# A change to a kernel

A Trainium2 kernel in raw Bass. Each change is traced through the code before it is run; then its result is given, and at the end why.

## The inputs

From the reference program:

~~~python
kernel_name = 'mk_gnn_resnorm_d4_gnn_r32_1ccc1c'
~~~

The reference program's inputs, by name, type and shape:

~~~text
x: float32 [3125, 64]
src: int32 [100000]
dst: int32 [100000]
edge_attr_2: float32 [100000, 2]
edge_attr_64: float32 [100000, 64]
L0_gnn_Wq: float32 [64, 64]
L0_gnn_bq: float32 [64]
L0_gnn_Wk: float32 [64, 64]
L0_gnn_bk: float32 [64]
L0_gnn_We: float32 [64, 64]
L0_gnn_be: float32 [64]
L0_gnn_Wv: float32 [64, 64]
L0_gnn_bv: float32 [64]
L2_gnn_attn_w: float32 [128]
L3_gnn_W_fc: float32 [64, 64]
L3_gnn_W_attn: float32 [1, 386]
L3_gnn_W_edge: float32 [2, 2]
L3_gnn_W_e2n: float32 [64, 2]
L3_gnn_W_m1: float32 [64, 64]
L3_gnn_W_m2: float32 [64, 64]
~~~

## The kernel

This version passes the check below. Parts that the changes do not touch are left out, as marked.

~~~python
import numpy as np
import concourse.bass as bass
from concourse import mybir
from contextlib import ExitStack, nullcontext
fp32, i32, u8 = mybir.dt.float32, mybir.dt.int32, mybir.dt.uint8
i8 = mybir.dt.int8
bf16, fp16, fp8 = mybir.dt.bfloat16, mybir.dt.float16, mybir.dt.float8e4
ALU, ACT, AX = mybir.AluOpType, mybir.ActivationFunctionType, mybir.AxisListType
P = 128
N, D, E = 3125, 64, 100000
H, DH = 4, 16
NT = -(-N // P)
NP = NT * P
# ... lines 14 to 18 left out
W = 64
# ... lines 20 to 31 left out
TL = G * C
UT = 16
TW = 6
QT, QW = 4, 20
UW = 88
# ... lines 37 to 40 left out
SLOTS = 7
# ... lines 42 to 44 left out
EA_AT = 96
# ... lines 46 to 54 left out
EPS = 1e-5
RT = 7
# ... lines 57 to 60 left out
def build(nc, x, src, dst, edge_attr_2, edge_attr_64, Wq, bq, Wk, bk, We, be, Wv, bv,
          attn_w, W_fc, W_attn, W_edge, W_e2n, W_m1, W_m2, out):
    ctx = ExitStack()
    with ctx:
        def sb(name, shape, dt=fp32):
            return ctx.enter_context(nc.sbuf_tensor(name, shape, dt))
        def sem(name):
            return ctx.enter_context(nc.semaphore(name))
        def dram(name, shape, dt=fp32):
            return nc.dram_tensor(name, shape, dt, kind="Internal").ap()
        def short_sem(name):
            return nc.alloc_semaphore(name=name)
        def bc(ap, axis, n):
            ap = ap.unsqueeze(axis)
            shape = list(ap.shape)
            shape[axis] = n
            return ap.to_broadcast(shape)
# ... lines 78 to 85 left out
        ident = sb("ident", [P, P])
# ... lines 87 to 98 left out
        xrow = sb("xrow", [P, NT, D])
        acc = sb("acc", [P, NP + W])
# ... lines 101 to 114 left out
        rows, tmp, total, qt = carve((NT, D + 4), (NT, D), (NT, D), (NT, D))
        kv, ea = carve((RS, C, 2 * D), (RS, C * D))
        stat = sb("stat", [P, 4, NT])
# ... lines 118 to 139 left out
        bank = [ctx.enter_context(nc.psum_tensor(f"bank{i}", [P, 512], fp32)) for i in range(8)]
# ... lines 141 to 198 left out
        with nc.Block() as block:
            @block.gpsimd
            def _(pool):
                nc.gpsimd.memset(ident[:, :], 0.0).then_inc(s_const, 1)
                nc.gpsimd.iota(iota_i[:, :], pattern=[[1, KC]], base=0, channel_multiplier=0).then_inc(s_const, 1)
                pool.wait_ge(s_const, 2)
                nc.gpsimd.affine_select(out=ident[:, :], in_=ident[:, :], compare_op=ALU.not_equal, fill=1.0,
                                        base=0, pattern=[[-1, P]], channel_multiplier=1).then_inc(s_const, 1)
                nc.gpsimd.memset(count_i[:, free_at:by_pool], 0)
            @block.sync
            def _(sp):
# ... lines 210 to 231 left out
                by_tile = "(t p) f -> p t f"
# ... lines 233 to 237 left out
            def _(act):
# ... lines 239 to 255 left out
                for k, ts in enumerate(MM0):
                    act.wait_ge(s_done, k + 1)
                    ps = bank[5 + k % 2][:, 0:len(ts) * 3 * D].rearrange("p (t n) -> p t n", n=3 * D)
                    nc.scalar.activation(tab[:, ts[0]:ts[-1] + 1, :], ps[:, :, 0:2 * D], ACT.Copy)
                    nc.scalar.activation(qt[:, ts[0]:ts[-1] + 1, :], ps[:, :, 2 * D:3 * D], ACT.Copy).then_inc(s_taken, 1)
                by_tile = "(t p) f -> p t f"
# ... lines 262 to 408 left out
        def project(tag, cols, K, rhs, evacuate, row_rep=None, beside=(lambda eng: None,) * 3):
# ... lines 410 to 416 left out
            with nc.Block() as block:
# ... lines 418 to 440 left out
                def _(act):
                    beside[1](act)
                    for k, ts in enumerate(groups):
                        act.wait_ge(turned, T + k + 1)
                        nc.scalar.activation(xT[0:D, ts[0] * P:(ts[-1] + 1) * P], bank[k % 2][0:D, 0:len(ts) * P], ACT.Copy).then_inc(copied, 1)
                    if row_rep is not None:
                        for k, (a, b) in enumerate(chunks):
                            act.wait_ge(arow, A + k + 1)
                            nc.scalar.activation(ad_row[:, a:b], bank[4 + k % 2][:, 0:b - a], ACT.Copy).then_inc(arow_out, 1)
                @block.vector
                def _(dve):
                    beside[2](dve)
                    for k, ts in enumerate(mms):
                        dve.wait_ge(done, M + k + 1)
                        ps = bank[2 + k % 2][:, 0:len(ts) * cols].rearrange("p (t n) -> p t n", n=cols)
                        evacuate(ts[0], ts[-1] + 1, ps).then_inc(taken, 1)
                    if row_rep is not None:
                        nc.vector.memset(ad_row[:, NP:NP + W], 0.0)
        def store_table(tag, pairs, way=lambda eng: nullcontext(), beside=None):
            stored = sem(f"{tag}_stored")
            with nc.Block() as block:
                @block.sync
                def _(sp):
                    with way(sp):
                        for t, view in pairs:
                            sp.dma_start(t, view).then_inc(stored, 16)
                        sp.wait_ge(stored, 16 * len(pairs))
                if beside is not None:
                    beside(block)
        by_tile = "(t p) f -> p t f"
# ... lines 471 to 509 left out
        def sweeps(eng, which=0):
# ... lines 511 to 560 left out
        cleared, q_in = short_sem("a_cleared"), short_sem("a_queries")
# ... lines 562 to 585 left out
            def _(pool):
                nj = sweeps(pool, 1)
                with pool.Fori(0, nj) as j:
                    def gather(g, s, m):
                        pool.wait_ge(idx_in[s], (j * uses(s) + m) * 16)
                        pass_on(pool)
                        for c in range(C):
                            nc.gpsimd.indirect_dma_start(
                                kv[:, s, c, :], None, kv_tab, bass.IndirectOffsetOnAxis(ap=idx[:, s, c:c + 1], axis=0)
                            ).then_inc(kv_in[s], 16)
                    each(pool, gather)
                    forget_rows(pool, kv_in, slot_free, cleared, (j + 1) * G + RS)
# ... lines 598 to 784 left out
                def _(pe):
                    with way(pe):
                        for k, ts in enumerate(groups):
                            for i, t in enumerate(ts):
                                last = nc.tensor.transpose(bank[k][:, i * M:(i + 1) * M], acc[0:M, t * P:(t + 1) * P], ident[0:M, 0:M])
                            last.then_inc(turned, 1)
                @block.vector
                def _(dve):
                    with way(dve):
                        for k, ts in enumerate(groups):
                            dve.wait_ge(turned, before + k + 1)
                            nc.vector.tensor_copy(rows[:, ts[0]:ts[-1] + 1, 0:M], bank[k][:, 0:len(ts) * M].rearrange("p (t m) -> p t m", m=M))
        var_ok, std_ok = sem("variance_ready"), sem("deviation_ready")
        norms = []
        def layernorm(tag, before, after, replicate=None):
            norms.append(tag)
            nth = len(norms)
            aux_in, aux_ok = (sem(f"{tag}_aux_in"), sem(f"{tag}_aux")) if replicate is not None else (None, None)
# ... lines 803 to 826 left out
                def _(act):
                    if replicate is not None:
                        replicate[1](act, aux_in, aux_ok)
                    act.wait_ge(var_ok, nth)
                    nc.scalar.activation(stat[:, 0, :], stat[:, 3, :], ACT.Sqrt).then_inc(std_ok, 1)
                @block.tensor
                def _(pe):
                    if replicate is not None:
                        replicate[0](pe, aux_in, aux_ok)
# ... lines 836 to 840 left out
            def _(dve):
                nc.vector.tensor_tensor(bits, count[:, 0, 0:NP].bitcast(i32), count[:, 1, 0:NP].bitcast(i32), ALU.bitwise_or)
                for h in range(2, NT):
                    dve.drain()
                    nc.vector.tensor_tensor(bits, bits, count[:, h, 0:NP].bitcast(i32), ALU.bitwise_or)
                dve.drain()
                nc.vector.tensor_reduce(small[:, 0:1], bits_u8[:, :], AX.X, ALU.max)
                dve.drain().then_inc(worst, 1)
                dve.wait_ge(worst_t, 1)
                nc.vector.tensor_reduce(sweeps_f[:, 0:1], bank[0][0:1, 0:P], AX.X, ALU.max)
                dve.drain()
                nc.vector.tensor_scalar(flag_i[:, 0:1], sweeps_f[:, 0:1], 16.0, None, ALU.is_ge)
            @block.tensor
            def _(pe):
                pe.wait_ge(worst, 1)
                nc.tensor.transpose(bank[0][0:1, 0:P], small[:, 0:1], ident[:, :]).then_inc(worst_t, 1)
# ... lines 857 to 862 left out
            def _(dve):
                with dve.If(many(dve) > 0):
                    with dve.Fori(0, G) as g:
                        nc.vector.tensor_tensor(lo_hot[:, :, :], bc(tile_lo[:, bass.ds(g, 1), :].rearrange("p g c -> p (g c)"), 2, P),
                                                bc(iota[:, :], 1, C), ALU.is_equal)
                        nc.vector.tensor_tensor(hi_hot, bc(tile_hi[:, bass.ds(g, 1), :].rearrange("p g c -> p (g c)"), 2, NT),
                                                bc(iota[:, 0:NT], 1, C), ALU.is_equal)
                        dve.drain().then_inc(gl_ok, 1)
                        dve.wait_ge(gl_used, g + 1)
                        pass_on(dve)
                    dve.wait_ge(gl_done, 1)
                    nc.vector.tensor_copy(out_deg[:, :], bank[6][:, 0:NT])
            @block.tensor
            def _(pe):
                with pe.If(many(pe) > 0):
                    nc.tensor.matmul(bank[6][:, 0:NT], zeros_b[:, :], zeros_b[:, 0:NT], start=True, stop=False, skip_group_check=True)
                    with pe.Fori(0, G) as g:
                        pe.wait_ge(gl_ok, g + 1)
                        pass_on(pe)
                        for c in range(C):
                            last = nc.tensor.matmul(bank[6][:, 0:NT], lo_hot[:, c, :], hi_hot[:, c, :], start=False, stop=False, skip_group_check=True)
                        last.then_inc(gl_used, 1)
                    nc.tensor.matmul(bank[6][:, 0:NT], zeros_b[:, :], zeros_b[:, 0:NT], start=False, stop=True, skip_group_check=True).then_inc(gl_done, 1)
# ... lines 886 to 926 left out
        with nc.Block() as block:
            @block.scalar
            def _(act):
                with act.If(many(act) < 1):
                    for h in range(NT):
                        act.drain()
                        nc.scalar.activation(bits_u8[:, :], count[:, h, 0:NP], ACT.Copy, scale=1.0 / EDGE, accum_out=out_deg[:, h:h + 1])
# ... lines 934 to 950 left out
            def _(dve):
                with dve.If(many(dve) < 1):
                    nc.vector.tensor_scalar(dis_one[:, :], dis[:, :], 1.0 / FP8_ONE, None, ALU.mult)
                    dve.drain().then_inc(x_ok, 1)
                    for k in range(3):
                        for q, ts in enumerate(HG):
# ... lines 957 to 959 left out
                            nc.vector.tensor_reduce(tmp[:, w, :], bank[m % 4][:, 0:len(ts) * 2 * D].rearrange("p (t k f) -> p t f k", k=2, f=D),
                                                    AX.X, ALU.add).then_inc(agg_used, 1)
# ... lines 962 to 964 left out
                            if k < 2:
                                into = both[(k + 1) % 2][:, w, :, :]
# ... lines 967 to 970 left out
                                nc.vector.tensor_tensor(into[:, :, 1, :], qt[:, w, :], into[:, :, 0, :], ALU.subtract).then_inc(x_ok, 1)
                            nc.vector.scalar_tensor_tensor(total[:, w, :], rows[:, w, 0:D], 1.0 / HOP_SCALE, total[:, w, :], ALU.mult, ALU.add)
        def sweep_pool(pool, table, width, into, idx_in, rows_in, slot_free, cleared, k=0):
# ... lines 974 to 984 left out
        def sweep_loads(sp, begun, slot_free, idx_in, k=0):
# ... lines 986 to 997 left out
        begun, slot_free, hot_ok, sum_ok = sem("h_begun"), sem("h_free"), sem("h_hot"), sem("h_sum")
        idx_in, rows_in = [sem(f"h_idx{s}") for s in range(NS)], [sem(f"h_rows{s}") for s in range(NS)]
        turned, stored, cleared = sem("h_turned"), sem("h_stored"), sem("h_cleared")
        def hop(k):
            with nc.Block() as block:
                @block.sync
                def _(sp):
                    with sp.If(many(sp) > 0):
                        sp.dma_start(hop_tab[k].rearrange(by_tile, p=P), qt[:, :, :]).then_inc(stored, 16)
                        sp.wait_ge(stored, 16 * (k + 1))
                        sweep_loads(sp, begun, slot_free, idx_in, k)
                @block.gpsimd
                def _(pool):
                    with pool.If(many(pool) > 0):
                        pool.wait_ge(stored, 16 * (k + 1))
                        sweep_pool(pool, hop_tab[k], D, g_edge, idx_in, rows_in, slot_free, cleared, k)
                @block.vector
                def _(dve):
                    with dve.If(many(dve) > 0):
# ... lines 1017 to 1021 left out
                        with dve.Fori(k * nj, (k + 1) * nj) as j:
# ... lines 1023 to 1025 left out
                            with dve.Fori(0, IT) as it:
                                for s in range(NS):
                                    g = it * NS + s
                                    n = j * G + g + 1
                                    nc.vector.tensor_tensor(hot[:, :, :], bc(dst_rel[:, bass.ds(g, 1), :].rearrange("p g c -> p (g c)"), 2, W),
                                                            bc(iota[:, 0:W], 1, C), ALU.is_equal).then_inc(hot_ok, 1)
                                    b = spans(dve, g)
                                    dve.wait_ge(sum_ok, n)
                                    nc.vector.tensor_tensor(acc[0:D, bass.ds(b, W)], acc[0:D, bass.ds(b, W)], bank[5][0:D, 0:W], ALU.add).then_inc(slot_free, 1)
# ... lines 1035 to 1089 left out
        e2n_rep = sb("e2n_rep", [P, 2, D])
# ... lines 1091 to 1093 left out
        att_in = sem("attn_w_loaded")
        with nc.Block() as block:
            @block.sync
            def _(sp):
                sp.dma_start(att_rep[:, :, :], attn_w.rearrange("(a k f) -> a k f", a=1, k=2).to_broadcast([P, 2, D])).then_inc(att_in, 16)
        layernorm("l1", l1_before, lambda dve: None)
        def attention(tag, table, M, edge_features, way=lambda eng: nullcontext(), prepare=(lambda eng: None,) * 3):
            begun, slot_free, cleared = sem(f"{tag}_begun"), sem(f"{tag}_free"), sem(f"{tag}_cleared")
            idx_in, rows_in = [sem(f"{tag}_idx{s}") for s in range(RS)], [sem(f"{tag}_rows{s}") for s in range(RS)]
            u_ok, added_ok, pm_ok, pm_t, nd_ok, top_rep, drop_ok, decay_ok, arg_ok, prob_ok, sum_ok = (
                sem(f"{tag}_{n}") for n in ("u", "added", "pmax", "pmaxT", "diag", "toprep", "drop", "decay", "arg", "prob", "sum"))
            with nc.Block() as block:
                @block.sync
                def _(sp):
                    with way(sp):
                        nj = sweeps(sp)
                        with sp.Fori(0, nj) as j:
                            sp.wait_ge(slot_free, j * G + RS)
                            pass_on(sp)
                            def load(g, s, m):
                                sp.wait_ge(slot_free, j * G + g + 1)
                                pass_on(sp)
                                load_idx(sp, g, s, isinstance(g, int) and g == G - 1, idx_in[s])
                            each(sp, load)
                @block.gpsimd
                def _(pool):
                    with way(pool):
                        nj = sweeps(pool)
                        with pool.Fori(0, nj) as j:
                            def gather(g, s, m):
                                pool.wait_ge(idx_in[s], (j * uses(s) + m) * 16)
                                pass_on(pool)
                                for c in range(C):
                                    nc.gpsimd.indirect_dma_start(
                                        g_edge[:, s, c, 0:D + 2], None, table, bass.IndirectOffsetOnAxis(ap=idx[:, s, c:c + 1], axis=0)
                                    ).then_inc(rows_in[s], 16)
                            each(pool, gather)
                            forget_rows(pool, rows_in, slot_free, cleared, (j + 1) * G + RS)
                @block.vector
                def _(dve):
                    with way(dve):
# ... lines 1135 to 1142 left out
                        with dve.Fori(0, nj) as j:
# ... lines 1144 to 1156 left out
                            def logits(g, s, m):
# ... lines 1158 to 1164 left out
                                nc.vector.tensor_reduce(pmax[:, p, :], logit[:, p, :, :].rearrange("p c n -> p n c"), AX.X, ALU.max).then_inc(pm_ok, 1)
                            def maxima(g, s, m):
# ... lines 1167 to 1171 left out
                                nc.vector.tensor_scalar(ndiag[:, :], ident[0:W, 0:W], nmax[:, 0:1], None, ALU.mult).then_inc(nd_ok, 1)
                            def exponents(g, s, m, b):
# ... lines 1174 to 1178 left out
                                nc.vector.tensor_tensor(arg[:, :, :], logit[:, p, :, :], bc(newtop[:, :], 1, C), ALU.subtract).then_inc(arg_ok, 1)
                                nc.vector.tensor_tensor(drop[:, :], top[:, bass.ds(b, W)], newtop[:, :], ALU.subtract).then_inc(drop_ok, 1)
                                dve.drain()
                                nc.vector.tensor_copy(top[:, bass.ds(b, W)], newtop[:, :])
                            def add_sums(g, s, m, b):
# ... lines 1184 to 1188 left out
                                nc.vector.tensor_tensor(acc[0:M, bass.ds(b, W)], acc[0:M, bass.ds(b, W)], bank[3][0:M, 0:W], ALU.add).then_inc(slot_free, 1)
# ... lines 1190 to 1232 left out
                def _(pe):
                    with way(pe):
                        prepare[2](pe)
                        nj = sweeps(pe)
                        with pe.Fori(0, nj) as j:
                            def turn(g, s, m):
                                pe.wait_ge(pm_ok, j * G + g + 1)
                                pass_on(pe)
                                nc.tensor.transpose(bank[s % 2][0:W, 0:P], pmax[:, s % 2, :], ident[:, :]).then_inc(pm_t, 1)
# ... lines 1242 to 1273 left out
        limits_ok, limits_moved, dg_ok, dg_rep, dg_out = (sem(f"d_{n}") for n in ("limits", "limits_moved", "diag", "diag_rep", "diag_out"))
# ... lines 1275 to 1335 left out
            def _(act):
                for k, ts in enumerate(quads):
                    if k == 2:
                        act.wait_ge(limits_ok, 3)
                        nc.scalar.activation(big_a, u_col, ACT.Exp, bias=limits[:, 0:1])
                        nc.scalar.activation(big_c, u_col, ACT.Exp, bias=limits[:, 1:2], scale=0.01)
                        nc.scalar.activation(big_r, ad_col[:, :], ACT.Exp, bias=limits[:, 2:3], scale=-0.99)
                    act.wait_ge(dg_rep, k + 1)
                    nc.scalar.activation(ad_row[:, ts[0] * P:(ts[-1] + 1) * P], bank[k % 2][:, 0:len(ts) * P], ACT.Copy).then_inc(dg_out, 1)
        def apart(eng):
            return eng.value_load(flag_i[0:1, 1:2], min_val=0, max_val=1)
        masked, signed, sign_free, mask_free, split_done, span_ok, raw_ok, raw_used = (
            sem(f"d_{n}") for n in ("masked", "signed", "sign_free", "mask_free", "split", "span_sums", "raw", "raw_used"))
# ... lines 1349 to 1353 left out
        with nc.Block() as block:
# ... lines 1355 to 1387 left out
            def _(pool):
                with pool.If(apart(pool) < 1):
# ... lines 1390 to 1401 left out
                    for t in range(NT):
# ... lines 1403 to 1410 left out
                        nc.gpsimd.tensor_tensor(rows[:, t, 0:W1], raw[:, s, 0, :], raw[:, s, 3, :], ALU.add).then_inc(raw_used, 1)
# ... lines 1412 to 1432 left out
            def _(act):
                with act.If(apart(act) < 1):
                    for n, (k, h) in enumerate(steps):
                        ts = SPANS[k]
                        cols = slice(ts[0] * P, (ts[-1] + 1) * P)
                        if n >= SR:
                            act.wait_ge(sign_free, n - SR + 1)
                        nc.scalar.activation(signs[:, n % SR, 0:len(ts) * P], ad_row[:, cols], ACT.Sign, bias=u_col[:, h:h + 1]).then_inc(signed, 1)
# ... lines 1441 to 1443 left out
            def _(dve):
                with general(dve):
                    nc.vector.tensor_copy(tab[:, :, 0:D], xrow[:, :, :])
                    nc.vector.tensor_copy(tab[:, :, D], u_col)
                    nc.vector.memset(tab[:, :, D + 1:D + 2], 1.0)
        store_table("l2", [(att_tab[0].rearrange(by_tile, p=P), tab[:, :, 0:D + 2])], general)
        attention("l2", att_tab[0], D + 2, False, general)
        read_back(D + 2, general, sem("l2_rows_turned"))
        def normalise(dve, width):
            nc.vector.tensor_scalar(stat[:, 0, :], rows[:, :, D + 1], 1e-30, None, ALU.max)
            dve.drain()
            nc.vector.reciprocal(stat[:, 1, :], stat[:, 0, :])
            dve.drain()
            nc.vector.tensor_tensor(tmp[:, :, :], rows[:, :, 0:D], bc(stat[:, 1, :], 2, D), ALU.mult)
            dve.drain()
        def l2_before(dve, aux_in, aux_ok):
            normalise(dve, D)
            nc.vector.tensor_scalar(total[:, :, :], tmp[:, :, :], 0.0, None, ALU.min)
            dve.drain().then_inc(aux_in, 1)
            dve.wait_ge(aux_ok, 1)
# ... lines 1464 to 1468 left out
        def l2_exp(act, aux_in, aux_ok):
            act.wait_ge(aux_in, 1)
            nc.scalar.activation(total[:, :, :], total[:, :, :], ACT.Exp).then_inc(aux_ok, 1)
# ... lines 1472 to 1546 left out
        loaded, zeroed3 = short_sem("e_loaded"), short_sem("e_zeroed")
        beside_pe, beside_act, beside_dve = short_sem("e_pe"), short_sem("e_act"), short_sem("e_dve")
        ea2_in = sem("edge_attr_2_loaded")
        f_a, f_b, f_c, f_d = sem("fold_in"), sem("fold_out"), sem("fold_reps"), sem("fold_e2n")
        with nc.Block() as block:
            @block.sync
            def _(sp):
                sp.dma_start(dst_t, edge_tab[2]).then_inc(loaded, 16)
                sp.dma_start(hi_t, edge_tab[1]).then_inc(loaded, 16)
                sp.dma_start(lo_t, edge_tab[0]).then_inc(loaded, 16)
                sp.wait_ge(zeroed3, 1)
                sp.dma_start(first_i[:, 0:TE + 1], bass.AP(tensor=dst.tensor, offset=0, ap=[[1, 1], [P, TE + 1]]),
                             allow_slow_non_contiguous=True).then_inc(loaded, 16)
                head = (TB - 1) * P
                full = TE - head
                sp.dma_start(ea_r[:, 0:TB - 1, :, :], edge_attr_2[0:head * P, :].rearrange("(k r e) c -> r k e c", r=P, e=P)).then_inc(loaded, 16)
                sp.dma_start(ea_r[0:full, TB - 1, :, :], edge_attr_2[head * P:TE * P, :].rearrange("(r e) c -> r e c", e=P)).then_inc(loaded, 16)
                sp.dma_start(ea_r[full:full + 1, TB - 1, 0:E - TE * P, :], edge_attr_2[TE * P:E, :].rearrange("(a e) c -> a e c", a=1)).then_inc(loaded, 16)
# ... lines 1565 to 1584 left out
            def _(pe):
                pe.wait_ge(f_a, 1)
                nc.tensor.matmul(bank[0][0:D, 0:1], wrow[:, 3, :], blk[:, 0:1], start=True, stop=True)
                nc.tensor.matmul(bank[1][0:D, 0:P], wrow[:, 3, :], attrep[:, :], start=True, stop=True)
                for i, (b, w) in enumerate(((1, 0), (2, 1), (4, 0), (5, 1))):
                    nc.tensor.matmul(bank[2][0:1, i * D:(i + 1) * D], blk[:, b:b + 1], wm[:, w, :], start=True, stop=True)
                nc.tensor.transpose(bank[3][0:2, 0:D], we2n[:, :], ident[0:D, 0:D])
                nc.tensor.matmul(bank[4][:, 0:2], w_e_rep[:, :], wedge[:, :], start=True, stop=True).then_inc(f_b, 1)
                pe.wait_ge(f_c, 1)
                nc.tensor.matmul(bank[5][:, 0:D], wedge_rep[:, 0, :], e2nT[:, :], start=True, stop=True)
                nc.tensor.matmul(bank[5][:, D:2 * D], wedge_rep[:, 1, :], e2nT[:, :], start=True, stop=True).then_inc(f_d, 1)
# ... lines 1596 to 1613 left out
        def tables_act(act):
            for n, (c, ks) in enumerate(ea_groups):
                act.wait_ge(beside_pe, n + 1)
                into = ea_t[:, ks[0] * P:min((ks[-1] + 1) * P, TL), c]
                nc.scalar.activation(into, bank[6 + n % 2][:, 0:into.shape[1]], ACT.Copy).then_inc(beside_act, 1)
        def tables_dve(dve):
# ... lines 1620 to 1639 left out
            for n, (of, most, into) in enumerate(((in_quad, QW - TW, quad_at), (in_unit, UW - TW, unit_at), (quad_in_unit, UW - QW, block_at))):
# ... lines 1641 to 1646 left out
                nc.vector.tensor_reduce(worst[:, n:n + 1], of, AX.X, ALU.max)
            nc.vector.tensor_copy(acc_at, unit_first)
            dve.wait_ge(beside_pe, 5)
            nc.vector.tensor_tensor(rel_t[:, 0:cut], dst_t[:, 0:cut], bank[6][:, 0:cut], ALU.subtract)
            nc.vector.tensor_tensor(rel_t[:, cut:TL], dst_t[:, cut:TL], bank[7][:, 0:TL - cut], ALU.subtract)
# ... lines 1652 to 1654 left out
            nc.vector.tensor_reduce(lim[:, 5:6], rel_t, AX.X, ALU.min)
# ... lines 1656 to 1658 left out
            nc.vector.tensor_reduce(lim[:, 4:5], kb_t, AX.X, ALU.max)
# ... lines 1660 to 1662 left out
            nc.vector.tensor_reduce(lim[:, 2:3], c_t, AX.X, ALU.max)
            nc.vector.tensor_reduce(lim[:, 3:4], c_t, AX.X, ALU.min)
            dve.drain()
            nc.vector.tensor_scalar(lim[:, 3:4], lim[:, 3:4], -1.0, None, ALU.mult)
        project("l3", D + 1, D, wfcT[:, :], lambda a, b, ps: nc.vector.tensor_copy(tab[:, a:b, 0:D + 1], ps), attrep[:, :],
# ... lines 1668 to 1671 left out
        reach_ok, reach_moved = short_sem("e_reach"), short_sem("e_reach_moved")
        def choose(block):
            @block.vector
            def _(dve):
                nc.vector.tensor_reduce(lim[:, 0:1], u3, AX.X, ALU.max)
                nc.vector.tensor_reduce(lim[:, 1:2], u3, AX.X, ALU.min)
# ... lines 1678 to 1681 left out
                nc.vector.tensor_reduce(lims[:, 0:4], bank[0][0:1, 0:4 * P].rearrange("a (k n) -> a k n", k=4), AX.X, ALU.max)
                nc.vector.tensor_reduce(lims[:, 4:6], bank[1][0:1, 0:2 * P].rearrange("a (k n) -> a k n", k=2), AX.X, ALU.max)
                dve.drain()
                nc.vector.tensor_tensor(lims[:, 6:7], lims[:, 0:1], lims[:, 2:3], ALU.add)
                nc.vector.tensor_reduce(lims[:, 7:8], lims[:, 0:4], AX.X, ALU.add)
# ... lines 1687 to 1691 left out
                nc.vector.tensor_reduce(worst[:, 6:7], worst[:, 0:6], AX.X, ALU.max)
# ... lines 1693 to 1697 left out
            def _(pe):
                pe.wait_ge(reach_ok, 1)
                for i in range(6):
                    last = nc.tensor.transpose(bank[i // 4][0:1, i % 4 * P:(i % 4 + 1) * P], lim[:, i:i + 1], ident[:, :])
                last.then_inc(reach_moved, 1)
                pe.wait_ge(reach_ok, 2)
                nc.tensor.matmul(bank[2][:, 0:1], ones[0:1, :], lims[:, 6:7], start=True, stop=True).then_inc(reach_moved, 1)
        store_table("l3", [(att_tab[1].rearrange(by_tile, p=P), tab[:, :, 0:D + 2]),
                           (v_tab.rearrange("(a n) w -> a n w", a=1), v_over)], beside=choose)
        mu_ok, zc_ok, mom_ok, root_in, root_ok, const_in, const_ok, zdone = (
            sem(f"m_{n}") for n in ("mean", "centred", "moment", "root_in", "root", "const_in", "const", "zdone"))
        def moments_pe(pe):
            for i, deg in enumerate((out_deg, in_deg)):
# ... lines 1711 to 1713 left out
            for i, deg in enumerate((out_deg, in_deg)):
                pe.wait_ge(zc_ok, i + 1)
                for t in range(NT):
                    nc.tensor.matmul(bank[2 + 2 * i][0:1, 0:D], deg[:, t:t + 1], total[:, t, :], start=t == 0, stop=t == NT - 1)
# ... lines 1718 to 1721 left out
        def moments_dve(dve):
            dve.wait_ge(mu_ok, 1)
            for i in range(2):
                nc.vector.tensor_scalar(mean_z[:, :], bank[i][:, 0:D], 1.0 / E, None, ALU.mult)
                dve.drain()
                nc.vector.tensor_tensor(tmp[:, :, :], tab[:, :, 0:D], bc(mean_z[:, :], 1, NT), ALU.subtract)
# ... lines 1728 to 1730 left out
                nc.vector.tensor_tensor(total[:, :, :], tmp[:, :, :], tmp[:, :, :], ALU.mult)
                dve.drain()
                nc.vector.tensor_tensor(qt[:, :, :], total[:, :, :], tmp[:, :, :], ALU.mult).then_inc(zc_ok, 1)
# ... lines 1734 to 1746 left out
            nc.vector.tensor_tensor(signs, signs, cubes, ALU.subtract)
# ... lines 1748 to 1754 left out
            nc.vector.tensor_reduce(konst[:, :], m_row[:, 4:8, :].rearrange("a k f -> a (k f)"), AX.X, ALU.add)
# ... lines 1756 to 1762 left out
        def moments_act(act):
# ... lines 1764 to 1766 left out
            nc.scalar.activation(squares, squares, ACT.Sqrt)
# ... lines 1768 to 1772 left out
        win_in, win_moved, shared_free, terms_ok = (short_sem(f"e_{n}") for n in ("windows_in", "windows_moved", "shared_free", "terms"))
        rows3, spread_in = [short_sem(f"e_rows{i}") for i in range(SLOTS)], [short_sem(f"e_spread{i}") for i in range(2)]
        lo_ok3, u_ok3, u_used, arg_d, prob_d, arg_p, prob_p, hot_d, hot_p, key_ok3, low_ok, main_ok, quad_added, cleared3, sum_d, sum_d_added, sum_p, sum_p_added, ea_put = (
            short_sem(f"e_{n}") for n in ("lo", "u", "u_used", "arg_d", "prob_d", "arg_p", "prob_p", "hot_d", "hot_p", "key", "low", "main",
                                          "quad_added", "cleared", "sum_d", "sum_d_added", "sum_p", "sum_p_added", "ea_put"))
# ... lines 1778 to 1783 left out
        def unit(i):
            return slice(i * UT, (i + 1) * UT)
        def punit(i):
            return slice((ND + i) * UT, (ND + i) * UT + tiles_of(i))
        with nc.Block() as block:
            @block.gpsimd
            def _(pool):
                with pool.If(apart3(pool) < 1):
                    for k in range(TB):
                        width = min(P, TL - k * P)
                        nc.gpsimd.indirect_dma_start(win_r[0:width, k, :], None, v_tab, bass.IndirectOffsetOnAxis(ap=start_i[0:width, k:k + 1], axis=0)
                                                     ).then_inc(win_in, 16)
                    for i in range(NPU):
                        s = i % SLOTS
                        if i >= SLOTS:
                            pool.wait_ge(sum_p, i - SLOTS + 1)
                        for j in range(tiles_of(i)):
                            t = (ND + i) * UT + j
                            nc.gpsimd.indirect_dma_start(ring[s][:, j, 0:D + 2], None, att_tab[1], bass.IndirectOffsetOnAxis(ap=src_i[:, t:t + 1], axis=0)
                                                         ).then_inc(rows3[s], 16)
            @block.sync
            def _(sp):
                with sp.If(apart3(sp) < 1):
                    head = (TB - 1) * P
                    sp.wait_ge(win_in, 16 * TB)
                    sp.dma_start(v_win[0:head, :].rearrange("(k r) w -> r k w", r=P), win_r[:, 0:TB - 1, :]).then_inc(win_moved, 16)
                    sp.dma_start(v_win[head:TL, :], win_r[0:TL - head, TB - 1, :]).then_inc(win_moved, 16)
                    sp.wait_ge(win_moved, 32)
                    sp.dma_start(vwin.rearrange("p t w -> p (t w)"), v_win[0:TL, :].rearrange("(a t) w -> a (t w)", a=1).to_broadcast([P, TL * TW])).then_inc(win_moved, 16)
                    sp.wait_ge(shared_free, 1)
                    for i in range(ND):
                        if i >= 2:
                            sp.wait_ge(lo_ok3, i - 1)
                        sp.dma_start(lo_spread[:, i % 2, :, :].rearrange("p t e -> p (t e)"),
                                     lo_tab[unit(i), :].rearrange("(a t) e -> a (t e)", a=1).to_broadcast([P, UT * P])).then_inc(spread_in[i % 2], 16)
            @block.vector
            def _(dve):
                with dve.If(apart3(dve) < 1):
                    nc.vector.memset(acc[:, :], 0.0)
                    nc.vector.tensor_tensor(stage[:, 2 * P:3 * P], ident[:, :], iota[:, :], ALU.mult)
                    nc.vector.tensor_tensor(dh, bc(rel_t, 2, TW), bc(iota[:, 0:TW], 1, TL), ALU.is_equal)
                    nc.vector.scalar_tensor_tensor(key_t, hi_t[:, 0:TD], float(TW), rel_t[:, 0:TD], ALU.mult, ALU.add)
                    dve.drain()
                    nc.vector.tensor_reduce(iota_col, stage[:, 2 * P:3 * P], AX.X, ALU.add)
# ... lines 1828 to 1830 left out
                    dve.drain().then_inc(shared_free, 1)
# ... lines 1832 to 1835 left out
                    nc.vector.tensor_tensor(u_rest, u3, u_parts[:, 0, :], ALU.subtract)
# ... lines 1837 to 1839 left out
                    nc.vector.tensor_tensor(u_rest, u_rest, u_parts[:, 1, :], ALU.subtract)
                    dve.drain()
                    nc.vector.tensor_copy(u_parts[:, 2, :], u_rest)
                    dve.wait_ge(win_moved, 48)
                    nc.vector.tensor_tensor(vwin, vwin, dh, ALU.mult)
                    dve.drain()
                    nc.vector.tensor_reduce(vc_t, vwin, AX.X, ALU.add)
                    dve.drain().then_inc(terms_ok, 1)
# ... lines 1848 to 1852 left out
                    def arguments(u_of, of, into, ready):
                        nc.vector.tensor_tensor(into, u_of, vc_t[:, of], ALU.add)
                        dve.drain()
                        nc.vector.scalar_tensor_tensor(into, into, 0.01, into, ALU.mult, ALU.max)
                        dve.drain()
                        nc.vector.tensor_tensor(into, into, kb_t[:, of], ALU.subtract).then_inc(ready, 1)
                    def turn_lo(i):
                        s = i % 2
                        dve.wait_ge(spread_in[s], 16 * (i // 2 + 1))
                        if i >= 2:
                            dve.wait_ge(u_ok3, i - 1)
                        nc.vector.tensor_scalar(lo_turned[:, s, :, :], lo_spread[:, s, :, :], iota_col, None, ALU.is_equal).then_inc(lo_ok3, 1)
                    def logits_d(i):
                        s = i % 2
                        nc.vector.tensor_tensor(hi_hots, bc(hi_t[:, unit(i)], 2, NT), bc(iota[:, 0:NT], 1, UT), ALU.is_equal)
                        dve.drain()
                        dve.wait_ge(u_ok3, i + 1)
                        nc.vector.tensor_tensor(hi_hots, bank[0][:, 0:UT * NT].rearrange("p (t h) -> p t h", h=NT), hi_hots, ALU.mult).then_inc(u_used, 1)
                        dve.drain()
                        nc.vector.tensor_reduce(cols_d[:, 0, s, :], hi_hots, AX.X, ALU.add)
                        dve.drain()
                        arguments(cols_d[:, 0, s, :], unit(i), cols_d[:, 0, s, :], arg_d)
                    def hots_d(i):
                        s = i % 2
                        dve.wait_ge(prob_d, i + 1)
                        if i >= 2:
                            dve.wait_ge(sum_d, i - 1)
                        nc.vector.tensor_tensor(dh_d[:, s, :, :], dh[:, unit(i), :], bc(cols_d[:, 1, s, :], 2, TW), ALU.mult).then_inc(hot_d, 1)
                    def logits_p(j):
                        n = tiles_of(j)
                        dve.wait_ge(rows3[j % SLOTS], gathered(j))
                        arguments(ring[j % SLOTS][:, 0:n, D], punit(j), cols_p[:, 0, j % PS, 0:n], arg_p)
                    def hots_p(j):
                        s, n = j % PS, tiles_of(j)
                        dve.wait_ge(prob_p, j + 1)
                        if j >= PS:
                            dve.wait_ge(sum_p, j - PS + 1)
                        nc.vector.tensor_tensor(dh_p[:, s, 0:n, :], dh[:, punit(j), :], bc(cols_p[:, 1, s, 0:n], 2, TW), ALU.mult).then_inc(hot_p, 1)
                    def keys(i, q):
                        for n in range(i * UT + q * QT, i * UT + (q + 1) * QT):
                            if n >= LOW_RING:
                                dve.wait_ge(main_ok, n - LOW_RING + 1)
                            nc.vector.tensor_scalar(keys_w[:, n % LOW_RING, :], iota_k, key_t[:, n:n + 1], None, ALU.is_equal).then_inc(key_ok3, 1)
                    def add_quad(i, q, at):
                        n = i * (UT // QT) + q
                        dve.wait_ge(main_ok, (n + 1) * QT)
                        into = blocks[:, i % 2, :, bass.ds(at, QW)]
                        nc.vector.tensor_tensor(into, into, bank[2 + n % 2][:, 0:NT * QW].rearrange("p (h w) -> p h w", w=QW), ALU.add).then_inc(quad_added, 1)
# ... lines 1901 to 1904 left out
                    def add_sums(i):
                        for j in beside_of[i]:
                            at = registers(acc_at[:, ND + j:ND + j + 1], NP + W - UW)[0]
                            dve.wait_ge(sum_p, j + 1)
                            into = acc[0:D + 4, bass.ds(at, UW)]
                            nc.vector.tensor_tensor(into, into, bank[5 + 2 * (j % 2)][0:D + 4, 0:UW], ALU.add).then_inc(sum_p_added, 1)
# ... lines 1911 to 1914 left out
                        dve.wait_ge(sum_d, i + 1)
                        into = acc[0:D + 2, bass.ds(at, UW)]
                        nc.vector.tensor_tensor(into, into, bank[4 + 2 * (i % 2)][0:D + 2, 0:UW], ALU.add)
                        into = acc[EA_AT:EA_AT + 2, bass.ds(at, UW)]
                        nc.vector.tensor_tensor(into, into, bank[1][0:2, 0:UW], ALU.add).then_inc(sum_d_added, 1)
# ... lines 1920 to 1926 left out
                    for i in range(ND):
# ... lines 1928 to 1935 left out
                        dve.wait_ge(cleared3, i + 1)
# ... lines 1937 to 1957 left out
            def _(act):
                with act.If(apart3(act) < 1):
                    moments_act(act)
                    def clear(i):
                        flat = blocks[:, i % 2, :, :].rearrange("p h w -> p (h w)")
                        if i >= 2:
                            act.wait_ge(sum_d, i - 1)
                        nc.scalar.activation(flat, zero_cols(NT * UW), ACT.Copy).then_inc(cleared3, 1)
                    def weights(i, first):
# ... lines 1967 to 1970 left out
                        for n in batch:
                            if n >= LOW_RING:
                                act.wait_ge(main_ok, n - LOW_RING + 1)
                            p = cols_d[:, 1, i % 2, n % UT:n % UT + 1]
                            minus_p = cols_d[:, 0, i % 2, n % UT:n % UT + 1]
                            nc.scalar.activation(low_w[:, n % LOW_RING, :], low_dist[:, n % LOW_RING, :], ACT.Relu, bias=p, scale=minus_p).then_inc(low_ok, 1)
                    def exponents_d(i):
                        s = i % 2
                        act.wait_ge(arg_d, i + 1)
                        nc.scalar.activation(cols_d[:, 1, s, :], cols_d[:, 0, s, :], ACT.Exp).then_inc(prob_d, 1)
# ... lines 1981 to 1983 left out
                    def edge_columns(j):
                        if j >= SLOTS:
                            act.wait_ge(sum_p, j - SLOTS + 1)
                        nc.scalar.activation(ring[j % SLOTS][:, 0:tiles_of(j), D + 2:D + 4], ea_t[:, punit(j), :], ACT.Copy).then_inc(ea_put, 1)
                    def exponents_p(j):
                        s, n = j % PS, tiles_of(j)
                        act.wait_ge(arg_p, j + 1)
                        nc.scalar.activation(cols_p[:, 1, s, 0:n], cols_p[:, 0, s, 0:n], ACT.Exp).then_inc(prob_p, 1)
                    act.wait_ge(terms_ok, 1)
# ... lines 1993 to 2012 left out
            def _(pe):
                with pe.If(apart3(pe) < 1):
# ... lines 2015 to 2018 left out
                    def sources(i):
                        s = i % 2
                        pe.wait_ge(lo_ok3, i + 1)
                        if i >= 1:
                            pe.wait_ge(u_used, i)
# ... lines 2024 to 2026 left out
                        last.then_inc(u_ok3, 1)
                    def weigh(i):
                        for q in range(UT // QT):
                            m = i * (UT // QT) + q
                            at = registers(quad_at[:, m * QT:(m + 1) * QT], QW - TW)
                            if m >= 2:
                                pe.wait_ge(quad_added, m - 1)
                            into = bank[2 + m % 2]
                            nc.tensor.matmul(into[:, 0:NT * QW], zeros_b[:, :], zero_cols(NT * QW), start=True, stop=False, skip_group_check=True)
                            for j in range(QT):
                                n = m * QT + j
                                pe.wait_ge(key_ok3, n + 1)
                                pe.wait_ge(low_ok, n + 1)
                                nc.tensor.matmul(into[:, 0:NT * QW].rearrange("p (h w) -> p h w", w=QW)[:, :, bass.ds(at[j], TW)], low_w[:, n % LOW_RING, :],
                                                 keys_w[:, n % LOW_RING, :].rearrange("p (h w) -> p h w", w=TW), start=False, stop=j == QT - 1,
                                                 skip_group_check=True).then_inc(main_ok, 1)
                    def edge_sum(i):
                        if i >= 1:
                            pe.wait_ge(sum_d_added, i)
                        nc.tensor.matmul(bank[1][0:2, 0:UW], zeros_b[:, 0:2], zero_cols(UW), start=True, stop=False, skip_group_check=True)
                        at = registers(unit_at[:, unit(i)], UW - TW)
                        pe.wait_ge(hot_d, i + 1)
                        for t in range(UT):
                            nc.tensor.matmul(bank[1][0:2, bass.ds(at[t], TW)], ea_t[:, i * UT + t, :], dh_d[:, i % 2, t, :], start=False, stop=t == UT - 1,
                                             skip_group_check=True)
                    def gathered_sum(j):
                        sum_of = bank[5 + 2 * (j % 2)]
                        if j >= 2:
                            pe.wait_ge(sum_p_added, j - 1)
                        nc.tensor.matmul(sum_of[0:D + 4, 0:UW], zeros_b[:, 0:D + 4], zero_cols(UW), start=True, stop=False, skip_group_check=True)
                        at = registers(unit_at[:, punit(j)], UW - TW)
                        pe.wait_ge(hot_p, j + 1)
                        pe.wait_ge(ea_put, j + 1)
                        for t in range(tiles_of(j)):
                            last = nc.tensor.matmul(sum_of[0:D + 4, bass.ds(at[t], TW)], ring[j % SLOTS][:, t, :], dh_p[:, j % PS, t, :], start=False,
                                                    stop=t == tiles_of(j) - 1, skip_group_check=True)
                        last.then_inc(sum_p, 1)
                    def block_sum(i):
                        pe.wait_ge(quad_added, (i + 1) * (UT // QT))
                        sum_of = bank[4 + 2 * (i % 2)]
                        for h in range(NT):
                            last = nc.tensor.matmul(sum_of[0:D + 2, 0:UW], tab[:, h, 0:D + 2], blocks[:, i % 2, h, :], start=h == 0, stop=h == NT - 1, skip_group_check=True)
                        last.then_inc(sum_d, 1)
                    sources(0)
                    sources(1)
                    for i in range(ND):
                        weigh(i)
                        if i + 2 < ND:
                            sources(i + 2)
                        edge_sum(i)
                        block_sum(i)
                        for j in beside_of[i]:
# ... lines 2079 to 2084 stand in the diff
                with general3(dve):
                    nc.vector.memset(ea2[:, G - 1, :, :], 0.0)
                    dve.drain().then_inc(zeroed3, 1)
            @block.sync
            def _(sp):
                with general3(sp):
                    full = (G - 1) * ST
                    sp.wait_ge(zeroed3, 2)
                    sp.dma_start(ea2[:, 0:G - 1, :, :], edge_attr_2[0:full, :].rearrange("(g p c) k -> p g c k", p=P, c=C)).then_inc(ea2_in, 16)
# ... lines 2094 to 2134 stand in the diff
def kernel(**inputs):
    import concourse.bacc as bacc
    from concourse.bass_utils import run_bass_kernel_spmd
    nc = bacc.Bacc("TRN2", target_bir_lowering=False, num_devices=1)
    arrays, args = {}, []
    for name in _INS:
        a = np.ascontiguousarray(inputs[name])
        arrays[f"in_{name}"] = a
        args.append(nc.dram_tensor(f"in_{name}", a.shape, mybir.dt.from_np(a.dtype), kind="ExternalInput").ap())
    out = nc.dram_tensor("out_0", (N, D), fp32, kind="ExternalOutput").ap()
    build(nc, *args, out)
    return run_bass_kernel_spmd(nc, [arrays], core_ids=[0]).results[0]["out_0"]
~~~

## The check

Each version is built for the chip and then run in the instruction-level simulator with its race detector on. The run must end, and the outputs must be finite and agree with the reference within bounds. A version can fail by a data race, a semaphore race, a deadlock, NaN or inf, wrong values, a read of memory that it has not written, or a refusal by the build. The simulator fills memory that was never written with NaN and refuses most reads of bytes that still belong to an earlier tile.

## Change 1, to the kernel above

~~~diff
--- before.py
+++ after.py
@@ -2079,6 +2079,8 @@
                             gathered_sum(j)
                     for j in beside_of[ND]:
                         gathered_sum(j)
+        nc.clear_and_free_semaphores([win_in, win_moved, shared_free, terms_ok, *rows3, *spread_in, lo_ok3, u_ok3, u_used, arg_d, prob_d, arg_p, prob_p,
+                                      hot_d, hot_p, key_ok3, low_ok, main_ok, quad_added, cleared3, sum_d, sum_d_added, sum_p, sum_p_added, ea_put])
         with nc.Block() as block:
             @block.vector
             def _(dve):
@@ -2094,41 +2096,75 @@
                     sp.dma_start(ea2[0:PL, G - 1, :, :], edge_attr_2[full:E, :].rearrange("(p c) k -> p c k", c=C)).then_inc(ea2_in, 16)
                     sp.wait_ge(ea2_in, 32)
         attention("l3", att_tab[1], D + 4, True, general3, prepare=(edge_terms, moments_act, moments_pe))
-        summed = short_sem("e_summed")
-        five = [range(t, t + 5) for t in range(0, NT, 5)]
         ME = EA_AT + 2
+        back = work_diag[:, 0, 0, 0:D + 1]
+        mask_of = [work_diag[:, 0, 1, k:k + 1] for k in range(2)]
+        back_ok, summed, shift_ok, square_ok, var3, std3, out_ok, stored = (
+            short_sem(f"o_{n}") for n in ("matrix", "summed", "centred", "squared", "variance", "deviation", "rows", "stored"))
+        sevens = [range(t, min(t + RT, NT)) for t in range(0, NT, RT)]
+        halves = [slice(0, 2 * RT), slice(2 * RT, NT)]
         with nc.Block() as block:
             @block.tensor
             def _(pe):
-                for k, ts in enumerate(five):
+                pe.wait_ge(back_ok, 1)
+                for k, ts in enumerate(sevens):
                     for j, t in enumerate(ts):
-                        last = nc.tensor.transpose(bank[k][:, j * ME:(j + 1) * ME], acc[0:ME, t * P:(t + 1) * P], ident[0:ME, 0:ME])
+                        last = nc.tensor.matmul(bank[k][:, j * (D + 1):(j + 1) * (D + 1)], acc[0:ME, t * P:(t + 1) * P], back[0:ME, :], start=True, stop=True)
                     last.then_inc(summed, 1)
             @block.vector
             def _(dve):
-                for k, ts in enumerate(five):
+                for k in range(2):
+                    nc.vector.tensor_tensor(mask_of[k], ident[:, D + 2 + k:D + 3 + k], ident[:, EA_AT + k:EA_AT + k + 1], ALU.add)
+                nc.vector.tensor_copy(back[:, D:D + 1], ident[:, D + 1:D + 2])
+                dve.drain()
+                nc.vector.scalar_tensor_tensor(back[:, 0:D], e2n_rep[:, 0, :], mask_of[0], ident[:, 0:D], ALU.mult, ALU.add)
+                dve.drain()
+                nc.vector.scalar_tensor_tensor(back[:, 0:D], e2n_rep[:, 1, :], mask_of[1], back[:, 0:D], ALU.mult, ALU.add).then_inc(back_ok, 1)
+                for k, ts in enumerate(sevens):
+                    w = slice(ts[0], ts[-1] + 1)
                     dve.wait_ge(summed, k + 1)
-                    ps = bank[k][:, 0:len(ts) * ME].rearrange("p (t m) -> p t m", m=ME)
-                    nc.vector.tensor_copy(rows[:, ts[0]:ts[-1] + 1, 0:D + 4], ps[:, :, 0:D + 4])
+                    ps = bank[k][:, 0:len(ts) * (D + 1)].rearrange("p (t m) -> p t m", m=D + 1)
+                    nc.vector.tensor_scalar(stat[:, 0, w], ps[:, :, D], 1e-30, None, ALU.max)
                     dve.drain()
-                    into = rows[:, ts[0]:ts[-1] + 1, D + 2:D + 4]
-                    nc.vector.tensor_tensor(into, into, ps[:, :, EA_AT:ME], ALU.add)
-        def l3_before(dve, aux_in, aux_ok):
-            for k in range(2):
-                nc.vector.tensor_tensor(total[:, :, :], bc(rows[:, :, D + 2 + k], 2, D), bc(e2n_rep[:, k, :], 1, NT), ALU.mult)
-                dve.drain()
-                nc.vector.tensor_tensor(rows[:, :, 0:D], rows[:, :, 0:D], total[:, :, :], ALU.add)
-                dve.drain()
-            normalise(dve, D)
-            nc.vector.tensor_tensor(xrow[:, :, :], xrow[:, :, :], tmp[:, :, :], ALU.add)
-        layernorm("l3", l3_before, lambda dve: None)
-        stored = sem("out_stored")
-        with nc.Block() as block:
+                    nc.vector.reciprocal(stat[:, 1, w], stat[:, 0, w])
+                    dve.drain()
+                    nc.vector.tensor_tensor(tmp[:, w, :], ps[:, :, 0:D], bc(stat[:, 1, w], 2, D), ALU.mult)
+                    dve.drain()
+                    nc.vector.tensor_tensor(xrow[:, w, :], xrow[:, w, :], tmp[:, w, :], ALU.add)
+                dve.drain()
+                nc.vector.tensor_reduce(stat[:, 0, :], xrow[:, :, :], AX.X, ALU.add)
+                dve.drain()
+                nc.vector.tensor_scalar(stat[:, 1, :], stat[:, 0, :], 1.0 / D, None, ALU.mult)
+                dve.drain()
+                for w in halves:
+                    nc.vector.tensor_tensor(tmp[:, w, :], xrow[:, w, :], bc(stat[:, 1, w], 2, D), ALU.subtract).then_inc(shift_ok, 1)
+                for k, w in enumerate(halves):
+                    dve.wait_ge(square_ok, k + 1)
+                    nc.vector.tensor_reduce(stat[:, 2, w], xrow[:, w, :], AX.X, ALU.add)
+                dve.drain()
+                nc.vector.tensor_scalar(stat[:, 3, :], stat[:, 2, :], 1.0 / D, EPS, ALU.mult, ALU.add)
+                dve.drain().then_inc(var3, 1)
+                dve.wait_ge(std3, 1)
+                nc.vector.reciprocal(stat[:, 1, :], stat[:, 0, :])
+                dve.drain()
+                for w in halves:
+                    nc.vector.tensor_tensor(xrow[:, w, :], tmp[:, w, :], bc(stat[:, 1, w], 2, D), ALU.mult).then_inc(out_ok, 1)
+            @block.scalar
+            def _(act):
+                for k, w in enumerate(halves):
+                    act.wait_ge(shift_ok, k + 1)
+                    nc.scalar.activation(xrow[:, w, :], tmp[:, w, :], ACT.Square).then_inc(square_ok, 1)
+                act.wait_ge(var3, 1)
+                nc.scalar.activation(stat[:, 0, :], stat[:, 3, :], ACT.Sqrt).then_inc(std3, 1)
+                act.wait_ge(out_ok, 1)
+                act.dma_start(out[0:2 * RT * P, :].rearrange(by_tile, p=P), xrow[:, 0:2 * RT, :]).then_inc(stored, 16)
+                act.wait_ge(stored, 48)
             @block.sync
             def _(sp):
-                sp.dma_start(out[0:(NT - 1) * P, :].rearrange(by_tile, p=P), xrow[:, 0:NT - 1, :]).then_inc(stored, 16)
+                sp.wait_ge(out_ok, 2)
+                sp.dma_start(out[2 * RT * P:(NT - 1) * P, :].rearrange(by_tile, p=P), xrow[:, 2 * RT:NT - 1, :]).then_inc(stored, 16)
                 sp.dma_start(out[(NT - 1) * P:N, :], xrow[0:NL, NT - 1, :]).then_inc(stored, 16)
-                sp.wait_ge(stored, 32)
+                sp.wait_ge(stored, 48)
 _INS = ["x", "src", "dst", "edge_attr_2", "edge_attr_64", "L0_gnn_Wq", "L0_gnn_bq", "L0_gnn_Wk", "L0_gnn_bk",
         "L0_gnn_We", "L0_gnn_be", "L0_gnn_Wv", "L0_gnn_bv", "L2_gnn_attn_w", "L3_gnn_W_fc", "L3_gnn_W_attn",
         "L3_gnn_W_edge", "L3_gnn_W_e2n", "L3_gnn_W_m1", "L3_gnn_W_m2"]
~~~

### Trace

1. Hunks in order.
   - H1: `nc.clear_and_free_semaphores([...])` for the `e_` semaphores of the block above, placed between two blocks.
   - H2: `five`, the transposes and the copies into `rows` go. New are `back` = `work_diag[:, 0, 0, 0:65]`, two one-column masks in `work_diag[:, 0, 1, 0:2]`, eight `o_` semaphores, `sevens` and `halves`.
   - H3: PE runs 25 matmuls into banks 0..3, signalling `summed`.
   - H4: DVE builds `back`, normalises from PSUM, adds to `xrow`, and does the layer norm on `stat`, `tmp`, `xrow`.
   - H5: ACT does Square, Sqrt and one store; SP does two stores. `l3_before`, `layernorm("l3")` and the old store block go.

2. H1. Are the cleared semaphores finished with? The last trips in the block above:
   - `spread_in` is waited in `turn_lo`.
   - `win_moved` is waited to 48.
   - `rows3` is waited through `gathered(j)`.
   - `main_ok` is waited in `add_quad`.
   - `u_used`'s last increment has no waiter (`pe.wait_ge(u_used, i)` stops below ND), but it comes from a DVE instruction inside the block and precedes the block's end.

   Names used afterwards, `zeroed3` and `ea2_in`, are not in the list. `attention("l3", ...)` makes its own `l3_` semaphores. `moments_pe` uses an `m_` name in the printed lines; most of `moments_act`, and `edge_terms`, are left out. The block right after the clear signals only `zeroed3` and `ea2_in`, neither of which is recycled, so a reused number is first touched one block later. About 34 are freed and 8 taken, so the supply grows.

3. H2 sizes. NT = ceil(3125/128) = 25 and RT = 7. `sevens` = 0-6, 7-13, 14-20, 21-24, giving banks 0..3. A group takes 7·65 = 455 fp32, within 512; the last takes 260. ME = 98. `halves` = 0:14 and 14:25. Tile 24 reads `acc[0:98, 3072:3200]`, inside NP = 3200.

4. H4, `back`. Mask k is `ident[:, 66+k] + ident[:, 96+k]`, which is one on partitions 66+k and 96+k. Column 64 is `ident[:, 65]`, which picks the weight sum in row 65. Columns 0:64 become identity on rows 0..63 plus `e2n_rep[0]` on rows 66 and 96 and `e2n_rep[1]` on rows 67 and 97. The product `acc.T @ back` is therefore rows 0:64 + (r66+r96)·e2n0 + (r67+r97)·e2n1, with the denominator in column 64. The old code formed the same: it added `ps[:, :, EA_AT:ME]` into columns 66, 67, multiplied by `e2n_rep`, and divided by column D+1. Row 64 meets only zeros.

5. Is `back` fully written before the read? Columns 0:64 come from the two `scalar_tensor_tensor`, column 64 from `tensor_copy`. The masks and the copy are followed by `dve.drain()`, then the first product, a drain, and the second product carrying `.then_inc(back_ok, 1)`. PE begins with `pe.wait_ge(back_ok, 1)`. The Trainium skill's Vector page warns that a same-engine read-after-write needs more than the pipeline flush; the explicit drains are those of the passing style. `work_diag`'s dtype and any overlap with `tmp` or `xrow` are in left-out lines; no fault can be rested on them.

6. Can an idle row of `acc` poison the product? Contraction now covers rows 68..95, which the old code transposed but never used. In the specialised path `nc.vector.memset(acc[:, :], 0.0)` covers all rows, and the adds write only `acc[0:D + 4]`, `acc[0:D + 2]` and `acc[EA_AT:EA_AT + 2]`, so those rows are zero. In the general path the clearing line is left out, though rows 96, 97 had to be finite there before as well. Zero times zero leaves nothing.

7. H3, PSUM. Each matmul has `start=True, stop=True` on disjoint columns and accumulates nothing, so the bank-wide bit clearing that the Trainium skill's PSUM page describes is harmless. Stationary [98,128], moving [98,65], output [128,65]: legal. `summed` goes 1..4 on each group's last matmul; matmuls complete in program order by the TensorE page. While DVE reads bank 0 after `summed >= 1`, PE writes bank 1: different banks, no collision. The trip k=3 reads bank 3 after `summed >= 4`.

8. H4 loop, k=0: `stat[:, 0, 0:7]` from column 64, drain, reciprocal into `stat[:, 1, 0:7]`, drain, multiply one PSUM and one SBUF input into `tmp`, drain, add into `xrow`. k=1 touches 7:14 and k=3 touches 21:25, disjoint. After k=3 comes a drain before the `tensor_reduce` over all of `xrow`. The sum and mean stages each drain. No chain is open.

9. Does Square overwrite `xrow` too early? DVE's subtraction of half 0 reads `xrow[:, 0:14]` and increments `shift_ok`; ACT waits 1, then writes only 0:14 while DVE reads 14:25. Half 1 waits 2. DVE reduces each half after `square_ok` 1 and 2. `stat[:, 2, :]` is drained before the scaling; EPS is added, and the drain carries `var3`. ACT writes `stat[:, 0, :]`, whose last DVE reader drained earlier. DVE waits `std3`, takes the reciprocal, drains, and writes `xrow` from `tmp`. ACT reads of `tmp` ended before `square_ok` 2. The arithmetic is the centred value over sqrt(var + EPS), which agrees with the printed Sqrt stage of `layernorm`; its other lines are left out.

10. Does the early ACT store collide? It waits `out_ok >= 1` and reads tiles 0..13; DVE is then writing 14..24. SP waits 2 and stores 14..23 to rows 1792:3072, then 53 rows of tile 24 to 3072:3125. The three destinations tile 0:3125. `stored` receives 16 from ACT's DMA and 32 from SP's; both engines wait for 48, the full total, which only all three together reach. The DMA page's warning about a shared semaphore concerns partial values, and none is awaited.

11. Deadlock check: PE waits for DVE's `back_ok` (waits on nothing); DVE waits `summed`; ACT waits `shift_ok`; DVE waits `square_ok`; ACT waits `var3`; DVE waits `std3`; then the stores. No cycle. The removed layernorm block's waits went with its only users.

12. Weighing: no printed line yields a fault. The riskiest new access is PE's read of `back` in borrowed `work_diag`, closed for ordering by `pe.wait_ge(back_ok, 1)`; its hidden placement is the remaining doubt, with the semaphore clear second. The forecast is a pass.

Verdict before the run: it passes the check (chance of passing: 77 in 100).

### Result

The version passed the check. It also gave the right result on a Trainium2 chip.

## Why change 1 passed

A near version failed with a semaphore race:

~~~text
SemaphoreRace: SP (I-29029) waits for semaphore $203 o_rows >= 2 but is not ordered after Pool (I-28925) (cleared it to 0), which can make it false again: on hardware the wait may pass before that, after it, or never.
~~~

From that version to this one:

~~~diff
--- before.py
+++ after.py
@@ -2080,4 +2080,6 @@
                     for j in beside_of[ND]:
                         gathered_sum(j)
+        nc.clear_and_free_semaphores([win_in, win_moved, shared_free, terms_ok, *rows3, *spread_in, lo_ok3, u_ok3, u_used, arg_d, prob_d, arg_p, prob_p,
+                                      hot_d, hot_p, key_ok3, low_ok, main_ok, quad_added, cleared3, sum_d, sum_d_added, sum_p, sum_p_added, ea_put])
         with nc.Block() as block:
             @block.vector
@@ -2097,6 +2099,4 @@
         ME = EA_AT + 2
         back = work_diag[:, 0, 0, 0:D + 1]
-        nc.clear_and_free_semaphores([win_in, win_moved, shared_free, terms_ok, *rows3, *spread_in, lo_ok3, u_ok3, u_used, arg_d, prob_d, arg_p, prob_p,
-                                      hot_d, hot_p, key_ok3, low_ok, main_ok, quad_added, cleared3, sum_d, sum_d_added, sum_p, sum_p_added, ea_put])
         mask_of = [work_diag[:, 0, 1, k:k + 1] for k in range(2)]
         back_ok, summed, shift_ok, square_ok, var3, std3, out_ok, stored = (
~~~

The most fragile place is reuse of semaphore numbers. `nc.clear_and_free_semaphores([...])` zeroes a list of `e_` semaphores and frees their numbers, so later `short_sem(f"o_{n}")` calls can take them.

The near version ran the clear immediately before allocating the `o_` semaphores and opening the output block. Its message: SP, I-29029, waits for `$203 o_rows >= 2` and is not ordered after Pool's I-28925, which cleared it to 0. `o_rows` is `out_ok`, waited in `sp.wait_ge(out_ok, 2)`. Number 203 was likely one of those just freed. The rule, from the message: a wait on a reused number must be ordered after the clear that freed it.

Here the clear stands before a block that touches only `zeroed3` and `ea2_in`, neither in the list, and before the whole `attention("l3", ...)` stage. The output block therefore opens only after those blocks. What orders Pool's clear before SP's wait is likely the end of an intervening block; the printed code does not show that mechanism, and the pass shows that no race was reported.

The data hand-offs also hold: `pe.wait_ge(back_ok, 1)` guards `back`, `act.wait_ge(shift_ok, k + 1)` guards the overwrite of `xrow`, and both store engines wait for `stored` 48, the sum of three DMAs of 16.

The trace in hindsight. The forecast was right. Step 2 decided it: it saw that a reused number "is first touched one block later", the distance the near version lacked, but did not say why it matters; step 12 ranked the clear only second. Step 2's "About 34 are freed" is false: 4 + 7 `rows3` + 2 `spread_in` + 7 + 7 + 5 gives 32. The counts of 455 and 260 columns and 53 last rows hold. Steps 5, 6 and 9 left doubts on unprinted lines: the type and placement of `work_diag`, the clearing of `acc` in the general path, and the rest of `layernorm`. The pass settles these for the path that the test inputs took; the other path was not shown to run.

To carry over. When semaphores are cleared and their numbers freed for reuse, check that something orders the first wait on a reused number after the clear, here likely the end of a block that stands between them: with the clear directly before the block that waits, the near version's wait was not ordered after Pool's clear.
